# A change to a kernel

A Trainium2 kernel in raw Bass. Each change is traced through the code before it is run; then its result is given, and at the end why.

## The inputs

The reference program's inputs, by name, type and shape:

~~~text
L0_attn_hidden_states: float32 [8, 512, 128]
L0_attn_rel_pos: float32 [1]
L0_attn_Wq: float32 [128, 128]
L0_attn_Wk: float32 [128, 128]
L0_attn_Wv: float32 [128, 128]
L0_attn_Wo: float32 [128, 128]
L0_ffn_fast_b: float32 [16, 16]
L0_ffn_w_fc: float32 [512, 128]
L0_ffn_w_proj: float32 [128, 512]
L0_ffn_u: float32 [512, 16]
L0_ffn_v: float32 [16, 128]
L0_ffn_gate: float32 []
~~~

## The kernel

This version passes the check below.

~~~python
from contextlib import ExitStack
import numpy as np
import concourse.bass as bass
from concourse import mybir
F32 = mybir.dt.float32
F32R = mybir.dt.float32r
ALU = mybir.AluOpType
ACT = mybir.ActivationFunctionType
P = 128
D = 128
H = 8
DK = D // H
SEQ = 512
NB = 8
TOK = NB * SEQ
CH = 64
NCH = SEQ // CH
NT = SEQ // P
FF = 512
NF = FF // P
RANK = 16
EPS = 1e-5
MIN_SCALE = 1e-5
HEADS_IN_GROUP = 2
NG = H // HEADS_IN_GROUP
GW = HEADS_IN_GROUP * DK
DVE_HEADS = 4
C_IDENT = 0
C_QTAB = C_IDENT + P
C_VTAB = C_QTAB + SEQ
C_BLOCK = C_VTAB + NT * H
C_CAUSAL = C_BLOCK + P
C_ROWS = C_CAUSAL + CH
C_ALL = C_ROWS + H
def constants():
    gamma = 1.0 - 2.0 ** (-5.0 - np.arange(H, dtype=np.float64))
    place = np.arange(SEQ)
    c = np.zeros((P, C_ALL), np.float64)
    c[:, C_IDENT:C_IDENT + P] = np.eye(P)
    head = np.arange(P) // DK
    c[:, C_QTAB:C_QTAB + SEQ] = gamma[head][:, None] ** (place + 1) * DK ** -0.5
    inverse = gamma[None, :] ** -(place[:, None] + 1.0)
    c[:, C_VTAB:C_VTAB + NT * H] = inverse.reshape(NT, P, H).transpose(1, 0, 2).reshape(P, NT * H)
    c[:, C_BLOCK:C_BLOCK + P] = head[:, None] == head[None, :]
    c[:, C_CAUSAL:C_CAUSAL + CH] = np.arange(CH)[None, :] >= (np.arange(P) % CH)[:, None]
    c[:, C_ROWS:C_ROWS + H] = head[:, None] == np.arange(H)[None, :]
    return c.astype(np.float32)
class Batch:
    def __init__(self, half, parity):
        self.half, self.parity = half, parity
        self.index = half * 2 + parity
    def next(self):
        return Batch(self.half, 1) if self.parity == 0 else Batch(self.half + 1, 0)
    def count(self, per_batch, k):
        return self.index * per_batch + k
def over_batches(engine, body):
    with engine.Fori(0, NB // 2 - 1) as half:
        for parity in range(2):
            body(Batch(half, parity), True)
    body(Batch(NB // 2 - 1, 0), True)
    body(Batch(NB // 2 - 1, 1), False)
def build(nc, x_tok, x_feat, qkv_weights, ffn_weights, rank_weights, const, out_feat):
    with ExitStack() as ctx:
        def sb(name, shape, dt=F32):
            return ctx.enter_context(nc.sbuf_tensor(name, shape, dt))
        def pb(name, shape):
            return ctx.enter_context(nc.psum_tensor(name, shape, F32))
        def sem(name):
            return ctx.enter_context(nc.semaphore(name))
        cst = sb("cst", [P, C_ALL])
        ident = cst[:, C_IDENT:C_IDENT + P]
        q_table = cst[:, C_QTAB:C_QTAB + SEQ]
        v_table = cst[:, C_VTAB:C_VTAB + NT * H].rearrange("p (t g s) -> p t g s", t=NT, s=HEADS_IN_GROUP)
        block_mask = cst[:, C_BLOCK:C_BLOCK + P]
        causal = cst[:, C_CAUSAL:C_CAUSAL + CH]
        head_rows = cst[:, C_ROWS:C_ROWS + H]
        wqkv = sb("wqkv", [P, 3, D])
        wqkv_hi = sb("wqkv_hi", [P, 3, D], F32R)
        wqkv_lo = sb("wqkv_lo", [P, 3, D], F32R)
        ffn_in = sb("ffn_in", [P, NF * D + FF + D])
        fc_in = ffn_in[:, 0:NF * D].rearrange("p (t d) -> p t d", d=D)
        proj_in = ffn_in[:, NF * D:NF * D + FF]
        wo_in = ffn_in[:, NF * D + FF:]
        wo_scaled = sb("wo_scaled", [P, D])
        wo = sb("wo", [P, D])
        fc_above = sb("fc_above", [P, NF, D])
        fc_below = sb("fc_below", [P, NF, D])
        fc_scaled = sb("fc_scaled", [P, NF, D])
        fc_t = sb("fc_t", [P, FF])
        w1 = sb("w1", [P, FF])
        w1_hi = sb("w1_hi", [P, FF], F32R)
        w1_lo = sb("w1_lo", [P, FF], F32R)
        proj_below = sb("proj_below", [P, FF])
        proj_tern = sb("proj_tern", [P, FF])
        w2 = sb("w2", [P, NF, D], F32R)
        absolute = sb("absolute", [P, FF])
        rank_in = sb("rank_in", [RANK, RANK + FF + D + 1])
        fb_in = rank_in[:, 0:RANK]
        u_in = rank_in[:, RANK:RANK + FF]
        v_in = rank_in[:, RANK + FF:RANK + FF + D]
        gate_in = rank_in[:, RANK + FF + D:]
        fbv = sb("fbv", [RANK, D])
        sums = sb("sums", [P, NF + 1])
        scale = sb("scale", [P, NF + 1])
        half_scale = sb("half_scale", [P, NF + 1])
        neg_half = sb("neg_half", [P, NF + 1])
        inv_scale2 = sb("inv_scale2", [P, 1])
        x_in = [sb(f"x_in{p}", [P, NT, D]) for p in range(2)]
        resid = sb("resid", [P, TOK])
        stats = sb("stats", [P, NT, 6])
        mean_var = sb("mean_var", [P, NT, 2])
        var_eps = sb("var_eps", [P, NT])
        std = sb("std", [P, NT])
        rstd0 = sb("rstd0", [P, NT])
        newton = sb("newton", [P, NT])
        newton2 = sb("newton2", [P, NT])
        rstd = sb("rstd", [P, NT])
        xn = sb("xn", [P, NT, D])
        xn_hi = sb("xn_hi", [P, SEQ], F32R)
        xn_lo = sb("xn_lo", [P, SEQ], F32R)
        q_dec = [sb(f"q_dec{p}", [P, SEQ]) for p in range(2)]
        q_exp = sb("q_exp", [P, H, SEQ])
        k_feat = sb("k_feat", [P, SEQ])
        k_tok = [sb(f"k_tok{p}", [P, NT, D]) for p in range(2)]
        v_pad = [sb(f"v_pad{p}", [P, NT, NG, HEADS_IN_GROUP * GW]) for p in range(2)]
        scores = sb("scores", [P, NT, H, CH])
        state = [sb(f"state{p}", [P, D]) for p in range(2)]
        o_feat = sb("o_feat", [P, NT, 2, CH])
        relu = [sb(f"relu{p}", [P, SEQ]) for p in range(2)]
        square = sb("square", [P, NF, SEQ])
        sq_hi = sb("sq_hi", [P, NF, SEQ], F32R)
        sq_lo = sb("sq_lo", [P, NF, SEQ], F32R)
        ps_score = [pb(f"ps_score{p}", [P, H * CH]) for p in range(2)]
        ps_work = [pb(f"ps_work{p}", [P, SEQ]) for p in range(2)]
        ps_state = pb("ps_state", [P, SEQ])
        ps_o = [pb(f"ps_o{p}", [P, SEQ]) for p in range(2)]
        ps_y = pb("ps_y", [P, SEQ])
        consts_in, x_loaded = sem("consts_in"), [sem(f"x_loaded{p}") for p in range(2)]
        wqkv_in, ffn_loaded, rank_loaded = sem("wqkv_in"), sem("ffn_loaded"), sem("rank_loaded")
        resid_loaded, out_stored = sem("resid_loaded"), sem("out_stored")
        zeroed, wqkv_rounded, wqkv_split = sem("zeroed"), sem("wqkv_rounded"), sem("wqkv_split")
        abs_summed, scale_step, fc_step = sem("abs_summed"), sem("scale_step"), sem("fc_step")
        fbv_done, fbv_gated, low_rank_done = sem("fbv_done"), sem("fbv_gated"), sem("low_rank_done")
        tern_ready, weights_turned = sem("tern_ready"), sem("weights_turned")
        weights_copied, w1_step, w1_split = sem("weights_copied"), sem("w1_step"), sem("w1_split")
        ln_step, var_ready, std_ready = sem("ln_step"), sem("var_ready"), sem("std_ready")
        rstd_ready, xn_ready = sem("rstd_ready"), sem("xn_ready")
        xt_done, xn_hi_ready, xn_lo_ready = sem("xt_done"), sem("xn_hi_ready"), sem("xn_lo_ready")
        q_done, k_done, vk_done = sem("q_done"), sem("k_done"), sem("vk_done")
        q_ready, k_ready, vk_ready = sem("q_ready"), sem("k_ready"), sem("vk_ready")
        q_heads_dve, q_heads_act = sem("q_heads_dve"), sem("q_heads_act")
        scores_done, scores_ready = sem("scores_done"), sem("scores_ready")
        state_done, state_ready = sem("state_done"), sem("state_ready")
        o_done, o_ready = sem("o_done"), sem("o_ready")
        h_done, relu_ready, square_ready = sem("h_done"), sem("relu_ready"), sem("square_ready")
        hi_ready, lo_ready = sem("hi_ready"), sem("lo_ready")
        y_done, result_ready = sem("y_done"), sem("result_ready")
        x_rows = x_tok.rearrange("(n t p) d -> p n t d", t=NT, p=P)
        def v_slots(v):
            return v.rearrange("p t g (s e) -> p t g s e", e=DK)[:, :, :, 0:4:3, :]
        block = ctx.enter_context(nc.Block())
        @block.sync
        def _(sync):
            sync.dma_start(x_in[0][:], x_rows[:, 0]).then_inc(x_loaded[0], 16)
            sync.dma_start(ffn_in[:], ffn_weights).then_inc(ffn_loaded, 16)
            sync.dma_start(cst[:], const).then_inc(consts_in, 16)
            sync.dma_start(x_in[1][:], x_rows[:, 1]).then_inc(x_loaded[1], 16)
            sync.dma_start(rank_in[:], rank_weights).then_inc(rank_loaded, 16)
            sync.dma_start(resid[:], x_feat).then_inc(resid_loaded, 16)
            def body(b, load_ahead):
                if load_ahead:
                    sync.wait_ge(xn_ready, b.count(1, 1))
                    src = x_tok[bass.ds((b.index + 2) * SEQ, SEQ), :].rearrange("(t p) d -> p t d", p=P)
                    sync.dma_start(x_in[b.parity][:], src).then_inc(x_loaded[b.parity], 16)
                sync.wait_ge(result_ready, b.count(1, 1))
                cols = bass.ds(b.index * SEQ, SEQ)
                sync.dma_start(out_feat[:, cols], resid[:, cols]).then_inc(out_stored, 16)
            with sync.Fori(0, NB // 2 - 1) as half:
                for parity in range(2):
                    body(Batch(half, parity), True)
            for parity in range(2):
                body(Batch(NB // 2 - 1, parity), False)
            sync.wait_ge(out_stored, 16 * NB)
        @block.gpsimd
        def _(pool):
            for p in range(2):
                nc.gpsimd.memset(v_pad[p][:], 0.0).then_inc(zeroed, 1)
            def body(b, has_next):
                for f in range(NF):
                    pool.wait_ge(hi_ready, b.count(NF, f + 1))
                    nc.gpsimd.tensor_tensor(sq_lo[:, f, :], square[:, f, :], sq_hi[:, f, :].bitcast(F32),
                                            ALU.subtract).then_inc(lo_ready, 1)
            over_batches(pool, body)
        @block.scalar
        def _(act):
            act.dma_start(wqkv[:], qkv_weights).then_inc(wqkv_in, 16)
            def root(b):
                act.wait_ge(var_ready, b.count(1, 1))
                nc.scalar.activation(std[:], var_eps[:], ACT.Sqrt).then_inc(std_ready, 1)
            def round_xn(b):
                act.wait_ge(xt_done, b.count(1, 1))
                nc.scalar.activation(xn_hi[:], ps_work[0][:], ACT.Copy).then_inc(xn_hi_ready, 1)
            def copy_k(b):
                act.wait_ge(k_done, b.count(1, 1))
                nc.scalar.activation(k_feat[:], ps_work[0][:], ACT.Copy).then_inc(k_ready, 1)
            def spread_q(b):
                act.wait_ge(q_ready, b.count(1, 1))
                for h in range(DVE_HEADS, H):
                    ins = nc.scalar.activation(q_exp[:, h, :], q_dec[b.parity][:], ACT.Copy,
                                               scale=head_rows[:, h:h + 1])
                ins.then_inc(q_heads_act, 1)
            first = Batch(0, 0)
            root(first)
            act.wait_ge(ffn_loaded, 16)
            for t in range(NF):
                nc.scalar.activation(absolute[:, t * D:(t + 1) * D], fc_in[:, t, :], ACT.Abs,
                                     accum_out=sums[:, t:t + 1]).then_inc(abs_summed, 1)
            act.wait_ge(wqkv_in, 16)
            nc.scalar.activation(wqkv_hi[:], wqkv[:], ACT.Copy).then_inc(wqkv_rounded, 1)
            round_xn(first)
            act.wait_ge(abs_summed, NF)
            nc.scalar.activation(absolute[:], proj_in, ACT.Abs,
                                 accum_out=sums[:, NF:NF + 1]).then_inc(abs_summed, 1)
            act.wait_ge(consts_in, 16)
            spread_q(first)
            copy_k(first)
            act.wait_ge(weights_turned, 1)
            nc.scalar.activation(fc_t[:], ps_o[0][:], ACT.Copy).then_inc(weights_copied, 1)
            act.wait_ge(weights_turned, 2)
            nc.scalar.activation(w2[:], ps_state[:].rearrange("p (t d) -> p t d", d=D),
                                 ACT.Copy).then_inc(weights_copied, 1)
            act.wait_ge(weights_turned, 3)
            nc.scalar.activation(wo[:], ps_y[:, 0:D], ACT.Copy).then_inc(weights_copied, 1)
            def take_relu(b, f):
                act.wait_ge(h_done, b.count(NF, f + 1))
                nc.scalar.activation(relu[f % 2][:], ps_work[f % 2][:], ACT.Relu).then_inc(relu_ready, 1)
            def take_square(b, f):
                act.wait_ge(relu_ready, b.count(NF, f + 1))
                nc.scalar.activation(square[:, f, :], relu[f % 2][:], ACT.Square).then_inc(square_ready, 1)
            def body(b, has_next):
                nxt = b.next()
                take_relu(b, 0)
                take_square(b, 0)
                if has_next:
                    root(nxt)
                take_relu(b, 1)
                take_square(b, 1)
                take_relu(b, 2)
                take_square(b, 2)
                take_relu(b, 3)
                if has_next:
                    round_xn(nxt)
                take_square(b, 3)
                if has_next:
                    spread_q(nxt)
                    copy_k(nxt)
                for side in range(2):
                    act.wait_ge(o_done, b.count(2, side + 1))
                    nc.scalar.activation(o_feat[:, :, side, :],
                                         ps_o[side][:, 0:NT * CH].rearrange("p (t c) -> p t c", c=CH),
                                         ACT.Copy).then_inc(o_ready, 1)
            over_batches(act, body)
        @block.vector
        def _(dve):
            LN_STEPS = 5
            def statistics(b):
                dve.wait_ge(x_loaded[b.parity], (b.half + 1) * 16)
                for t in range(NT):
                    ins = nc.vector.bn_stats(stats[:, t, :], x_in[b.parity][:, t, :])
                ins.then_inc(ln_step, 1)
            def variance(b):
                for t in range(NT):
                    ins = nc.vector.bn_aggr(mean_var[:, t, :], stats[:, t, :])
                ins.then_inc(ln_step, 1)
                dve.wait_ge(ln_step, b.count(LN_STEPS, 2))
                nc.vector.tensor_scalar(var_eps[:], mean_var[:, :, 1], EPS, None, ALU.add).then_inc(var_ready, 1)
            def inverse_root(b, step):
                if step == 0:
                    dve.wait_ge(std_ready, b.count(1, 1))
                    nc.vector.reciprocal(rstd0[:], std[:]).then_inc(ln_step, 1)
                elif step == 1:
                    dve.wait_ge(ln_step, b.count(LN_STEPS, 3))
                    nc.vector.tensor_tensor(newton[:], rstd0[:], var_eps[:], ALU.mult).then_inc(ln_step, 1)
                elif step == 2:
                    dve.wait_ge(ln_step, b.count(LN_STEPS, 4))
                    nc.vector.scalar_tensor_tensor(out=newton2[:], in0=newton[:], scalar=-0.5, in1=rstd0[:],
                                                   op0=ALU.mult, op1=ALU.mult).then_inc(ln_step, 1)
                else:
                    dve.wait_ge(ln_step, b.count(LN_STEPS, 5))
                    nc.vector.scalar_tensor_tensor(out=rstd[:], in0=newton2[:], scalar=1.5, in1=rstd0[:],
                                                   op0=ALU.add, op1=ALU.mult).then_inc(rstd_ready, 1)
            def normalise(b):
                dve.wait_ge(rstd_ready, b.count(1, 1))
                for t in range(NT):
                    ins = nc.vector.tensor_scalar(xn[:, t, :], x_in[b.parity][:, t, :], mean_var[:, t, 0:1],
                                                  rstd[:, t:t + 1], ALU.subtract, ALU.mult)
                ins.then_inc(xn_ready, 1)
            def low_xn(b):
                dve.wait_ge(xn_hi_ready, b.count(1, 1))
                nc.vector.tensor_tensor(xn_lo[:], ps_work[0][:], xn_hi[:].bitcast(F32),
                                        ALU.subtract).then_inc(xn_lo_ready, 1)
            def decay_q(b):
                dve.wait_ge(q_done, b.count(1, 1))
                nc.vector.tensor_tensor(q_dec[b.parity][:], ps_work[1][:], q_table,
                                        ALU.mult).then_inc(q_ready, 1)
            def spread_q(b):
                dve.wait_ge(q_ready, b.count(1, 1))
                for h in range(DVE_HEADS):
                    ins = nc.vector.tensor_scalar(q_exp[:, h, :], q_dec[b.parity][:],
                                                  head_rows[:, h:h + 1], None, ALU.mult)
                ins.then_inc(q_heads_dve, 1)
            def take_vk(b, side):
                dve.wait_ge(vk_done, b.count(2, side + 1))
                bank = ps_work[1 - side][:].rearrange("p (t w) -> p t w", t=2)
                tiles = slice(2 * side, 2 * side + 2)
                for t in range(2):
                    tile = 2 * side + t
                    nc.vector.tensor_tensor(
                        v_slots(v_pad[b.parity][:])[:, tile],
                        bank[:, t, 0:D].rearrange("p (g s e) -> p g s e", s=HEADS_IN_GROUP, e=DK),
                        v_table[:, tile].unsqueeze(3).broadcast_to([P, NG, HEADS_IN_GROUP, DK]), ALU.mult)
                nc.vector.tensor_copy(k_tok[b.parity][:, tiles, :], bank[:, :, D:2 * D]).then_inc(vk_ready, 1)
            def mask_scores(b, pair):
                dve.wait_ge(scores_done, b.count(NT, pair + 1))
                nc.vector.tensor_tensor(
                    scores[:, pair], ps_score[pair % 2][:].rearrange("p (h i) -> p h i", h=H),
                    causal.unsqueeze(1).broadcast_to([P, H, CH]), ALU.mult).then_inc(scores_ready, 1)
            def take_state(b, c):
                dve.wait_ge(state_done, b.count(NCH - 1, c))
                nc.vector.tensor_tensor(state[c % 2][:], ps_state[:, 0:D], block_mask,
                                        ALU.mult).then_inc(state_ready, 1)
            def high_square(b, f):
                dve.wait_ge(square_ready, b.count(NF, f + 1))
                nc.vector.tensor_copy(sq_hi[:, f, :], square[:, f, :]).then_inc(hi_ready, 1)
            def finish(b):
                dve.wait_ge(y_done, b.count(1, 1))
                cols = bass.ds(b.index * SEQ, SEQ)
                nc.vector.scalar_tensor_tensor(out=resid[:, cols], in0=ps_y[:], scalar=scale[:, NF:NF + 1],
                                               in1=resid[:, cols], op0=ALU.mult,
                                               op1=ALU.add).then_inc(result_ready, 1)
            first = Batch(0, 0)
            statistics(first)
            dve.wait_ge(ln_step, 1)
            variance(first)
            for step in range(4):
                inverse_root(first, step)
            normalise(first)
            dve.wait_ge(abs_summed, NF)
            nc.vector.tensor_scalar(scale[:, 0:NF], sums[:, 0:NF], 1.0 / D, MIN_SCALE, ALU.mult,
                                    ALU.max).then_inc(scale_step, 1)
            dve.wait_ge(scale_step, 1)
            nc.vector.tensor_scalar(half_scale[:, 0:NF], scale[:, 0:NF], 0.5, None, ALU.mult)
            nc.vector.tensor_scalar(neg_half[:, 0:NF], scale[:, 0:NF], -0.5, None, ALU.mult).then_inc(scale_step, 1)
            dve.wait_ge(wqkv_rounded, 1)
            nc.vector.tensor_tensor(wqkv_lo[:], wqkv[:], wqkv_hi[:].bitcast(F32),
                                    ALU.subtract).then_inc(wqkv_split, 1)
            dve.wait_ge(scale_step, 2)
            def ternary_fc(t):
                nc.vector.tensor_scalar(fc_above[:, t, :], fc_in[:, t, :], half_scale[:, t:t + 1],
                                        scale[:, t:t + 1], ALU.is_gt, ALU.mult)
                return nc.vector.tensor_scalar(fc_below[:, t, :], fc_in[:, t, :], neg_half[:, t:t + 1],
                                               scale[:, t:t + 1], ALU.is_lt, ALU.mult)
            ternary_fc(0)
            low_xn(first)
            ternary_fc(1)
            ternary_fc(2)
            ternary_fc(3).then_inc(fc_step, 1)
            dve.wait_ge(consts_in, 16)
            decay_q(first)
            dve.wait_ge(fc_step, 1)
            nc.vector.tensor_tensor(fc_scaled[:], fc_above[:], fc_below[:], ALU.subtract).then_inc(tern_ready, 1)
            spread_q(first)
            dve.wait_ge(fbv_done, 1)
            nc.vector.tensor_scalar(fbv[:], ps_y[0:RANK, 0:D], gate_in, None, ALU.mult).then_inc(fbv_gated, 1)
            dve.wait_ge(zeroed, 2)
            take_vk(first, 0)
            dve.wait_ge(weights_copied, 1)
            dve.wait_ge(low_rank_done, 1)
            nc.vector.tensor_tensor(w1[:], ps_o[1][:], fc_t[:], ALU.add).then_inc(w1_step, 1)
            take_vk(first, 1)
            dve.wait_ge(w1_step, 1)
            nc.vector.tensor_copy(w1_hi[:], w1[:]).then_inc(w1_step, 1)
            dve.wait_ge(w1_step, 2)
            nc.vector.tensor_tensor(w1_lo[:], w1[:], w1_hi[:].bitcast(F32), ALU.subtract).then_inc(w1_split, 1)
            dve.wait_ge(abs_summed, NF + 1)
            nc.vector.tensor_scalar(scale[:, NF:], sums[:, NF:], 1.0 / FF, MIN_SCALE, ALU.mult,
                                    ALU.max).then_inc(scale_step, 1)
            dve.wait_ge(scale_step, 3)
            nc.vector.tensor_scalar(half_scale[:, NF:], scale[:, NF:], 0.5, None, ALU.mult)
            nc.vector.tensor_scalar(neg_half[:, NF:], scale[:, NF:], -0.5, None, ALU.mult)
            nc.vector.reciprocal(inv_scale2[:], scale[:, NF:]).then_inc(scale_step, 1)
            dve.wait_ge(scale_step, 4)
            nc.vector.tensor_scalar(wo_scaled[:], wo_in, inv_scale2[:], None, ALU.mult)
            nc.vector.tensor_scalar(proj_below[:], proj_in, neg_half[:, NF:], None, ALU.is_lt).then_inc(fc_step, 1)
            dve.wait_ge(fc_step, 2)
            nc.vector.scalar_tensor_tensor(out=proj_tern[:], in0=proj_in, scalar=half_scale[:, NF:],
                                           in1=proj_below[:], op0=ALU.is_gt,
                                           op1=ALU.subtract).then_inc(tern_ready, 1)
            dve.wait_ge(resid_loaded, 16)
            def body(b, has_next):
                nxt = b.next()
                def norm_step(step):
                    if has_next:
                        inverse_root(nxt, step)
                if has_next:
                    statistics(nxt)
                    dve.wait_ge(ln_step, nxt.count(LN_STEPS, 1))
                mask_scores(b, 0)
                if has_next:
                    variance(nxt)
                mask_scores(b, 1)
                take_state(b, 1)
                high_square(b, 0)
                norm_step(0)
                high_square(b, 1)
                norm_step(1)
                mask_scores(b, 2)
                norm_step(2)
                mask_scores(b, 3)
                norm_step(3)
                high_square(b, 2)
                if has_next:
                    normalise(nxt)
                take_state(b, 2)
                high_square(b, 3)
                if has_next:
                    low_xn(nxt)
                take_state(b, 3)
                if has_next:
                    decay_q(nxt)
                take_state(b, 4)
                if has_next:
                    spread_q(nxt)
                take_state(b, 5)
                if has_next:
                    take_vk(nxt, 0)
                take_state(b, 6)
                if has_next:
                    take_vk(nxt, 1)
                take_state(b, 7)
                finish(b)
            over_batches(dve, body)
        @block.tensor
        def _(pe):
            mm = nc.tensor.matmul
            def turn_xn(b, after=None):
                pe.wait_ge(xn_ready, b.count(1, 1))
                if after is not None:
                    pe.wait_ge(relu_ready, after.count(NF, 3))
                for t in range(NT):
                    ins = nc.tensor.transpose(ps_work[0][:, t * P:(t + 1) * P], xn[:, t, :], ident)
                ins.then_inc(xt_done, 1)
            def three_terms(out, w_hi, w_lo, x_hi, x_lo):
                mm(out, w_hi, x_hi, start=True, stop=False)
                mm(out, w_hi, x_lo, start=False, stop=False)
                return mm(out, w_lo, x_hi, start=False, stop=True)
            def project_q(b, after=None):
                pe.wait_ge(xn_hi_ready, b.count(1, 1))
                pe.wait_ge(xn_lo_ready, b.count(1, 1))
                if after is not None:
                    pe.wait_ge(relu_ready, after.count(NF, 4))
                three_terms(ps_work[1][:], wqkv_hi[:, 0, :], wqkv_lo[:, 0, :], xn_hi[:], xn_lo[:]).then_inc(q_done, 1)
            def project_k(b):
                three_terms(ps_work[0][:], wqkv_hi[:, 1, :], wqkv_lo[:, 1, :], xn_hi[:], xn_lo[:]).then_inc(k_done, 1)
            def project_vk(b, side):
                pe.wait_ge(q_ready if side == 0 else k_ready, b.count(1, 1))
                for t in range(2):
                    toks = slice((2 * side + t) * P, (2 * side + t + 1) * P)
                    out = ps_work[1 - side][:, t * 2 * D:(t + 1) * 2 * D]
                    vk_hi, vk_lo = wqkv_hi[:, 2:0:-1, :], wqkv_lo[:, 2:0:-1, :]
                    mm(out, xn_hi[:, toks], vk_hi, start=True, stop=False)
                    mm(out, xn_hi[:, toks], vk_lo, start=False, stop=False)
                    ins = mm(out, xn_lo[:, toks], vk_hi, start=False, stop=True)
                ins.then_inc(vk_done, 1)
            def score(b, pair):
                if pair == 0:
                    pe.wait_ge(k_ready, b.count(1, 1))
                    pe.wait_ge(q_heads_dve, b.count(1, 1))
                    pe.wait_ge(q_heads_act, b.count(1, 1))
                if pair >= 2:
                    pe.wait_ge(scores_ready, b.count(NT, pair - 1))
                for side in range(2):
                    toks = slice((2 * pair + side) * CH, (2 * pair + side + 1) * CH)
                    ins = mm(ps_score[pair % 2][side * CH:(side + 1) * CH, :], k_feat[:, toks],
                             q_exp[:, :, toks], start=True, stop=True)
                ins.then_inc(scores_done, 1)
            def hidden(b, f):
                if f == 0:
                    pe.wait_ge(vk_ready, b.count(2, 2))
                    pe.wait_ge(w1_split, 1)
                if f >= 2:
                    pe.wait_ge(relu_ready, b.count(NF, f - 1))
                cols = slice(f * P, (f + 1) * P)
                three_terms(ps_work[f % 2][:], w1_hi[:, cols], w1_lo[:, cols], xn_hi[:], xn_lo[:]).then_inc(h_done, 1)
            def chunk(b, c):
                pair, side = c // 2, c % 2
                rows = slice(side * CH, (side + 1) * CH)
                cols = slice(pair * CH, (pair + 1) * CH)
                if c == 0:
                    pe.wait_ge(vk_ready, b.count(2, 2))
                if side == 0:
                    pe.wait_ge(scores_ready, b.count(NT, pair + 1))
                if c > 0:
                    pe.wait_ge(state_ready, b.count(NCH - 1, c))
                if c < NCH - 1:
                    mm(ps_state[:, 0:D], k_tok[b.parity][rows, pair, :],
                       v_slots(v_pad[b.parity][:])[rows, pair], start=(c == 0), stop=True,
                       skip_group_check=True).then_inc(state_done, 1)
                if c > 0:
                    mm(ps_o[side][:, cols], state[c % 2][:],
                       q_dec[b.parity][:, c * CH:(c + 1) * CH], start=True, stop=False)
                for s in range(HEADS_IN_GROUP):
                    for g in range(NG):
                        ins = mm(ps_o[side][g * GW:(g + 1) * GW, cols],
                                 v_pad[b.parity][rows, pair, g, s * GW:(s + 1) * GW],
                                 scores[rows, pair, g * HEADS_IN_GROUP + s, :],
                                 start=(c == 0 and s == 0), stop=(s == HEADS_IN_GROUP - 1))
                if c >= NCH - 2:
                    ins.then_inc(o_done, 1)
            def second_product(b, tiles):
                for f in tiles:
                    pe.wait_ge(hi_ready, b.count(NF, f + 1))
                    mm(ps_y[:], w2[:, f, :], sq_hi[:, f, :], start=(f == 0), stop=False)
                    pe.wait_ge(lo_ready, b.count(NF, f + 1))
                    mm(ps_y[:], w2[:, f, :], sq_lo[:, f, :], start=False, stop=False)
            def output_product(b):
                pe.wait_ge(o_ready, b.count(2, 2))
                mm(ps_y[:], wo[:], o_feat[:].rearrange("p t s c -> p (t s c)"), start=False,
                   stop=True).then_inc(y_done, 1)
            first = Batch(0, 0)
            pe.wait_ge(consts_in, 16)
            turn_xn(first)
            pe.wait_ge(rank_loaded, 16)
            mm(ps_y[0:RANK, 0:D], fb_in, v_in, start=True, stop=True).then_inc(fbv_done, 1)
            pe.wait_ge(wqkv_split, 1)
            project_q(first)
            project_k(first)
            pe.wait_ge(tern_ready, 1)
            for t in range(NF):
                ins = nc.tensor.transpose(ps_o[0][:, t * P:(t + 1) * P], fc_scaled[:, t, :], ident)
            ins.then_inc(weights_turned, 1)
            project_vk(first, 0)
            pe.wait_ge(fbv_gated, 1)
            mm(ps_o[1][:], fbv[:], u_in, start=True, stop=True).then_inc(low_rank_done, 1)
            project_vk(first, 1)
            pe.wait_ge(tern_ready, 2)
            for t in range(NF):
                ins = nc.tensor.transpose(ps_state[:, t * P:(t + 1) * P], proj_tern[:, t * P:(t + 1) * P], ident)
            ins.then_inc(weights_turned, 1)
            nc.tensor.transpose(ps_y[:, 0:D], wo_scaled[:], ident).then_inc(weights_turned, 1)
            def body(b, has_next):
                nxt = b.next()
                score(b, 0)
                hidden(b, 0)
                score(b, 1)
                hidden(b, 1)
                pe.wait_ge(weights_copied, 3)
                chunk(b, 0)
                score(b, 2)
                hidden(b, 2)
                score(b, 3)
                hidden(b, 3)
                if has_next:
                    turn_xn(nxt, b)
                chunk(b, 1)
                chunk(b, 2)
                if has_next:
                    project_q(nxt, b)
                chunk(b, 3)
                if has_next:
                    project_k(nxt)
                chunk(b, 4)
                if has_next:
                    project_vk(nxt, 0)
                chunk(b, 5)
                if has_next:
                    project_vk(nxt, 1)
                chunk(b, 6)
                second_product(b, range(0, 2))
                chunk(b, 7)
                second_product(b, range(2, NF))
                output_product(b)
            over_batches(pe, body)
def kernel(L0_attn_hidden_states, L0_attn_rel_pos, L0_attn_Wq, L0_attn_Wk, L0_attn_Wv, L0_attn_Wo,
           L0_ffn_fast_b, L0_ffn_w_fc, L0_ffn_w_proj, L0_ffn_u, L0_ffn_v, L0_ffn_gate):
    import concourse.bacc as bacc
    from concourse.bass_utils import run_bass_kernel_spmd
    x = np.asarray(L0_attn_hidden_states).reshape(TOK, D)
    w_fc = np.asarray(L0_ffn_w_fc).reshape(NF, P, D).transpose(1, 0, 2).reshape(P, NF * D)
    gate = np.broadcast_to(np.asarray(L0_ffn_gate).reshape(1, 1), (RANK, 1))
    arrays = {
        "x_tok": x,
        "x_feat": x.T,
        "qkv_weights": np.stack([np.asarray(w) for w in (L0_attn_Wq, L0_attn_Wk, L0_attn_Wv)], axis=1),
        "ffn_weights": np.concatenate([w_fc, np.asarray(L0_ffn_w_proj), np.asarray(L0_attn_Wo).T], axis=1),
        "rank_weights": np.concatenate([np.asarray(L0_ffn_fast_b).T, np.asarray(L0_ffn_u).T,
                                        np.asarray(L0_ffn_v), gate], axis=1),
        "const": constants(),
    }
    arrays = {name: np.ascontiguousarray(a) for name, a in arrays.items()}
    nc = bacc.Bacc("TRN2", target_bir_lowering=False, num_devices=1)
    args = [nc.dram_tensor(name, a.shape, mybir.dt.from_np(a.dtype), kind="ExternalInput").ap()
            for name, a in arrays.items()]
    out = nc.dram_tensor("out_feat", (D, TOK), F32, kind="ExternalOutput").ap()
    build(nc, *args, out)
    r = run_bass_kernel_spmd(nc, [arrays], core_ids=[0])
    got = np.asarray(r.results[0]["out_feat"])
    return np.ascontiguousarray(got.T).reshape(NB, SEQ, D)
~~~

## The check

Each version is built for the chip and then run in the instruction-level simulator with its race detector on. The run must end, and the outputs must be finite and agree with the reference within bounds. A version can fail by a data race, a semaphore race, a deadlock, NaN or inf, wrong values, a read of memory that it has not written, or a refusal by the build. The simulator fills memory that was never written with NaN and refuses most reads of bytes that still belong to an earlier tile. The race detector takes semaphore waits and drains, with what follows from them, as order. Queue order serves between TensorE's matmuls and transposes, except in the row-tile case below; on another engine it does not order a compute instruction's write after an earlier compute instruction's read, whatever the distance. It also counts as data races, when nothing orders them, two engines on one PSUM bank and 32-partition quadrant, reads included; two matmuls from different row tiles of one tiling mode into one bank and quadrant; and two Pool instructions in which different Q7 cores both read or both write the same 16 partitions, the cores being counted from each operand's start partition. A wait on an engine's compute instruction covers its earlier compute instructions. Most reads of SBUF or PSUM bytes last written under another tensor's name are refused, padding included.

## Change 1, to the kernel above

~~~diff
--- before.py
+++ after.py
@@ -56,9 +56,9 @@
 def over_batches(engine, body):
     with engine.Fori(0, NB // 2 - 1) as half:
         for parity in range(2):
-            body(Batch(half, parity), True)
-    body(Batch(NB // 2 - 1, 0), True)
-    body(Batch(NB // 2 - 1, 1), False)
+            body(Batch(half, parity), 2)
+    body(Batch(NB // 2 - 1, 0), 1)
+    body(Batch(NB // 2 - 1, 1), 0)
 def build(nc, x_tok, x_feat, qkv_weights, ffn_weights, rank_weights, const, out_feat):
     with ExitStack() as ctx:
         def sb(name, shape, dt=F32):
@@ -119,8 +119,8 @@
         xn_hi = sb("xn_hi", [P, SEQ], F32R)
         xn_lo = sb("xn_lo", [P, SEQ], F32R)
         q_dec = [sb(f"q_dec{p}", [P, SEQ]) for p in range(2)]
-        q_exp = sb("q_exp", [P, H, SEQ])
-        k_feat = sb("k_feat", [P, SEQ])
+        q_exp = [sb(f"q_exp{p}", [P, H, SEQ]) for p in range(2)]
+        k_feat = [sb(f"k_feat{p}", [P, SEQ]) for p in range(2)]
         k_tok = [sb(f"k_tok{p}", [P, NT, D]) for p in range(2)]
         v_pad = [sb(f"v_pad{p}", [P, NT, NG, HEADS_IN_GROUP * GW]) for p in range(2)]
         scores = sb("scores", [P, NT, H, CH])
@@ -167,25 +167,29 @@
             sync.dma_start(x_in[1][:], x_rows[:, 1]).then_inc(x_loaded[1], 16)
             sync.dma_start(rank_in[:], rank_weights).then_inc(rank_loaded, 16)
             sync.dma_start(resid[:], x_feat).then_inc(resid_loaded, 16)
-            def body(b, load_ahead):
-                if load_ahead:
-                    sync.wait_ge(xn_ready, b.count(1, 1))
-                    src = x_tok[bass.ds((b.index + 2) * SEQ, SEQ), :].rearrange("(t p) d -> p t d", p=P)
-                    sync.dma_start(x_in[b.parity][:], src).then_inc(x_loaded[b.parity], 16)
+            def load_x(b, into):
+                sync.wait_ge(xn_ready, b.index - 1)
+                src = x_tok[bass.ds(b.index * SEQ, SEQ), :].rearrange("(t p) d -> p t d", p=P)
+                sync.dma_start(x_in[into][:], src).then_inc(x_loaded[into], 16)
+            def store(b):
                 sync.wait_ge(result_ready, b.count(1, 1))
                 cols = bass.ds(b.index * SEQ, SEQ)
                 sync.dma_start(out_feat[:, cols], resid[:, cols]).then_inc(out_stored, 16)
-            with sync.Fori(0, NB // 2 - 1) as half:
+            for parity in range(2):
+                load_x(Batch(1, parity), parity)
+            with sync.Fori(0, NB // 2 - 2) as half:
                 for parity in range(2):
-                    body(Batch(half, parity), True)
-            for parity in range(2):
-                body(Batch(NB // 2 - 1, parity), False)
+                    load_x(Batch(half + 2, parity), parity)
+                    store(Batch(half, parity))
+            with sync.Fori(NB // 2 - 2, NB // 2) as half:
+                for parity in range(2):
+                    store(Batch(half, parity))
             sync.wait_ge(out_stored, 16 * NB)
         @block.gpsimd
         def _(pool):
             for p in range(2):
                 nc.gpsimd.memset(v_pad[p][:], 0.0).then_inc(zeroed, 1)
-            def body(b, has_next):
+            def body(b, later):
                 for f in range(NF):
                     pool.wait_ge(hi_ready, b.count(NF, f + 1))
                     nc.gpsimd.tensor_tensor(sq_lo[:, f, :], square[:, f, :], sq_hi[:, f, :].bitcast(F32),
@@ -202,11 +206,11 @@
                 nc.scalar.activation(xn_hi[:], ps_work[0][:], ACT.Copy).then_inc(xn_hi_ready, 1)
             def copy_k(b):
                 act.wait_ge(k_done, b.count(1, 1))
-                nc.scalar.activation(k_feat[:], ps_work[0][:], ACT.Copy).then_inc(k_ready, 1)
+                nc.scalar.activation(k_feat[b.parity][:], ps_work[0][:], ACT.Copy).then_inc(k_ready, 1)
             def spread_q(b):
                 act.wait_ge(q_ready, b.count(1, 1))
                 for h in range(DVE_HEADS, H):
-                    ins = nc.scalar.activation(q_exp[:, h, :], q_dec[b.parity][:], ACT.Copy,
+                    ins = nc.scalar.activation(q_exp[b.parity][:, h, :], q_dec[b.parity][:], ACT.Copy,
                                                scale=head_rows[:, h:h + 1])
                 ins.then_inc(q_heads_act, 1)
             first = Batch(0, 0)
@@ -224,6 +228,7 @@
             act.wait_ge(consts_in, 16)
             spread_q(first)
             copy_k(first)
+            root(first.next())
             act.wait_ge(weights_turned, 1)
             nc.scalar.activation(fc_t[:], ps_o[0][:], ACT.Copy).then_inc(weights_copied, 1)
             act.wait_ge(weights_turned, 2)
@@ -237,21 +242,21 @@
             def take_square(b, f):
                 act.wait_ge(relu_ready, b.count(NF, f + 1))
                 nc.scalar.activation(square[:, f, :], relu[f % 2][:], ACT.Square).then_inc(square_ready, 1)
-            def body(b, has_next):
-                nxt = b.next()
+            def body(b, later):
+                nxt, ahead = b.next(), b.next().next()
                 take_relu(b, 0)
                 take_square(b, 0)
-                if has_next:
-                    root(nxt)
+                if later > 1:
+                    root(ahead)
                 take_relu(b, 1)
                 take_square(b, 1)
                 take_relu(b, 2)
                 take_square(b, 2)
                 take_relu(b, 3)
-                if has_next:
+                if later > 0:
                     round_xn(nxt)
                 take_square(b, 3)
-                if has_next:
+                if later > 0:
                     spread_q(nxt)
                     copy_k(nxt)
                 for side in range(2):
@@ -303,10 +308,10 @@
                 dve.wait_ge(q_done, b.count(1, 1))
                 nc.vector.tensor_tensor(q_dec[b.parity][:], ps_work[1][:], q_table,
                                         ALU.mult).then_inc(q_ready, 1)
-            def spread_q(b):
+            def spread_q(b, part):
                 dve.wait_ge(q_ready, b.count(1, 1))
-                for h in range(DVE_HEADS):
-                    ins = nc.vector.tensor_scalar(q_exp[:, h, :], q_dec[b.parity][:],
+                for h in range(part * DVE_HEADS // 2, (part + 1) * DVE_HEADS // 2):
+                    ins = nc.vector.tensor_scalar(q_exp[b.parity][:, h, :], q_dec[b.parity][:],
                                                   head_rows[:, h:h + 1], None, ALU.mult)
                 ins.then_inc(q_heads_dve, 1)
             def take_vk(b, side):
@@ -362,14 +367,18 @@
                                                scale[:, t:t + 1], ALU.is_lt, ALU.mult)
             ternary_fc(0)
             low_xn(first)
+            statistics(first.next())
             ternary_fc(1)
             ternary_fc(2)
             ternary_fc(3).then_inc(fc_step, 1)
+            dve.wait_ge(ln_step, first.next().count(LN_STEPS, 1))
+            variance(first.next())
             dve.wait_ge(consts_in, 16)
             decay_q(first)
             dve.wait_ge(fc_step, 1)
             nc.vector.tensor_tensor(fc_scaled[:], fc_above[:], fc_below[:], ALU.subtract).then_inc(tern_ready, 1)
-            spread_q(first)
+            spread_q(first, 0)
+            spread_q(first, 1)
             dve.wait_ge(fbv_done, 1)
             nc.vector.tensor_scalar(fbv[:], ps_y[0:RANK, 0:D], gate_in, None, ALU.mult).then_inc(fbv_gated, 1)
             dve.wait_ge(zeroed, 2)
@@ -396,48 +405,54 @@
             nc.vector.scalar_tensor_tensor(out=proj_tern[:], in0=proj_in, scalar=half_scale[:, NF:],
                                            in1=proj_below[:], op0=ALU.is_gt,
                                            op1=ALU.subtract).then_inc(tern_ready, 1)
+            for step in range(4):
+                inverse_root(first.next(), step)
+            normalise(first.next())
             dve.wait_ge(resid_loaded, 16)
-            def body(b, has_next):
-                nxt = b.next()
-                def norm_step(step):
-                    if has_next:
-                        inverse_root(nxt, step)
-                if has_next:
-                    statistics(nxt)
-                    dve.wait_ge(ln_step, nxt.count(LN_STEPS, 1))
+            def body(b, later):
+                nxt, ahead = b.next(), b.next().next()
+                if later > 1:
+                    statistics(ahead)
+                    dve.wait_ge(ln_step, ahead.count(LN_STEPS, 1))
                 mask_scores(b, 0)
-                if has_next:
-                    variance(nxt)
+                if later > 1:
+                    variance(ahead)
                 mask_scores(b, 1)
+                high_square(b, 0)
                 take_state(b, 1)
-                high_square(b, 0)
-                norm_step(0)
+                if later > 1:
+                    inverse_root(ahead, 0)
                 high_square(b, 1)
-                norm_step(1)
+                if later > 1:
+                    inverse_root(ahead, 1)
+                take_state(b, 2)
+                if later > 1:
+                    inverse_root(ahead, 2)
+                high_square(b, 2)
+                if later > 1:
+                    inverse_root(ahead, 3)
+                take_state(b, 3)
+                if later > 0:
+                    low_xn(nxt)
+                high_square(b, 3)
                 mask_scores(b, 2)
-                norm_step(2)
-                mask_scores(b, 3)
-                norm_step(3)
-                high_square(b, 2)
-                if has_next:
-                    normalise(nxt)
-                take_state(b, 2)
-                high_square(b, 3)
-                if has_next:
-                    low_xn(nxt)
-                take_state(b, 3)
-                if has_next:
+                if later > 0:
                     decay_q(nxt)
                 take_state(b, 4)
-                if has_next:
-                    spread_q(nxt)
+                if later > 0:
+                    spread_q(nxt, 0)
                 take_state(b, 5)
-                if has_next:
+                if later > 0:
+                    spread_q(nxt, 1)
+                mask_scores(b, 3)
+                if later > 0:
                     take_vk(nxt, 0)
                 take_state(b, 6)
-                if has_next:
+                if later > 0:
                     take_vk(nxt, 1)
                 take_state(b, 7)
+                if later > 1:
+                    normalise(ahead)
                 finish(b)
             over_batches(dve, body)
         @block.tensor
@@ -475,14 +490,14 @@
             def score(b, pair):
                 if pair == 0:
                     pe.wait_ge(k_ready, b.count(1, 1))
-                    pe.wait_ge(q_heads_dve, b.count(1, 1))
+                    pe.wait_ge(q_heads_dve, b.count(2, 2))
                     pe.wait_ge(q_heads_act, b.count(1, 1))
                 if pair >= 2:
                     pe.wait_ge(scores_ready, b.count(NT, pair - 1))
                 for side in range(2):
                     toks = slice((2 * pair + side) * CH, (2 * pair + side + 1) * CH)
-                    ins = mm(ps_score[pair % 2][side * CH:(side + 1) * CH, :], k_feat[:, toks],
-                             q_exp[:, :, toks], start=True, stop=True)
+                    ins = mm(ps_score[pair % 2][side * CH:(side + 1) * CH, :], k_feat[b.parity][:, toks],
+                             q_exp[b.parity][:, :, toks], start=True, stop=True)
                 ins.then_inc(scores_done, 1)
             def hidden(b, f):
                 if f == 0:
@@ -548,32 +563,32 @@
                 ins = nc.tensor.transpose(ps_state[:, t * P:(t + 1) * P], proj_tern[:, t * P:(t + 1) * P], ident)
             ins.then_inc(weights_turned, 1)
             nc.tensor.transpose(ps_y[:, 0:D], wo_scaled[:], ident).then_inc(weights_turned, 1)
-            def body(b, has_next):
-                nxt = b.next()
+            def body(b, later):
+                nxt, ahead = b.next(), b.next().next()
                 score(b, 0)
                 hidden(b, 0)
                 score(b, 1)
                 hidden(b, 1)
                 pe.wait_ge(weights_copied, 3)
                 chunk(b, 0)
+                hidden(b, 2)
+                chunk(b, 1)
+                hidden(b, 3)
+                if later > 0:
+                    turn_xn(nxt, b)
+                chunk(b, 2)
                 score(b, 2)
-                hidden(b, 2)
-                score(b, 3)
-                hidden(b, 3)
-                if has_next:
-                    turn_xn(nxt, b)
-                chunk(b, 1)
-                chunk(b, 2)
-                if has_next:
+                if later > 0:
                     project_q(nxt, b)
                 chunk(b, 3)
-                if has_next:
+                if later > 0:
                     project_k(nxt)
                 chunk(b, 4)
-                if has_next:
+                score(b, 3)
+                if later > 0:
                     project_vk(nxt, 0)
                 chunk(b, 5)
-                if has_next:
+                if later > 0:
                     project_vk(nxt, 1)
                 chunk(b, 6)
                 second_product(b, range(0, 2))
~~~

### Trace

1. Hunks in order.
- `over_batches` passes 2 / 1 / 0 instead of a flag.
- `q_exp` and `k_feat` become pairs indexed by parity.
- Sync: `load_x` waits `xn_ready >= index - 1`. Two loads precede the loops, the loops are 0..1 and 2..3, and stores are split out.
- Pool: a parameter is renamed.
- ACT: `copy_k` and `spread_q` write the parity buffers. `root(first.next())` joins the prologue and `root(ahead)` the body.
- DVE: `spread_q` has two parts. The prologue gains batch 1's statistics, variance, inverse root and normalise; the body works on `ahead` and is reordered.
- PE: `score` waits `q_heads_dve` at `count(2, 2)` and reads the parity buffers. `score(b, 2)`, `score(b, 3)` and the `hidden` calls move.

2. Trips. The loop gives batches 0..5 with later=2, so `ahead` is 2..7. Batch 6 has later=1 and nxt 7; batch 7 has 0. Batches 0 and 1 are normalised in the prologue, so every batch is normalised once. `Batch(half,1).next().next()` is `(half+1,1)`, which is right.

3. Sync. Batch 2 loads at `xn_ready >= 1`, batch 3 at 2. Loop half=0: load 4 (needs 3), store 0, load 5 (needs 4), store 1. Half=1: load 6 (5), store 2, load 7 (6), store 3. Then stores 4..7, and 16*8 is awaited. Batch j overwrites the buffer of j-2, and `xn_ready >= j-1` means normalise of j-2 is complete; its statistics reads are earlier on DVE. Can sync block DVE? Body 3 needs load 5, which needs `xn_ready` 4 (end of body 1) and store 0. Body 5 needs load 7, which needs 6 (end of body 3) and store 2. All lie in the past of the need. `x_loaded[p]` never has two DMAs in flight on one semaphore, because the former load was consumed before `xn_ready` rose; 16, 32, 48, 64 match `(half + 1) * 16`.

4. `ln_step`. Batch 0 gives 5, statistics(1) 6, variance 7 (waited as `count(5, 2)` = 7), inverse root 8, 9, 10. Body 0: statistics(2) 11, wait 11. The order of batches stays monotone. `var_ready` and `std_ready` rise once a batch.

5. `mean_var` is single. Does `variance(ahead)` in body b+1 overwrite it while `normalise` at the end of body b still reads? DVE queue order would not serve. But `dve.wait_ge(ln_step, ahead.count(LN_STEPS, 1))` waits on the statistics instruction issued after that normalise, and it covers earlier DVE work. The same wait covers `stats`, `var_eps`, `rstd`, `rstd0` and `newton`. In the prologue `first.next().count(LN_STEPS, 1)` does so for normalise(0). ACT's read of `var_eps` is covered by `std_ready` of the batch before. `std`, rewritten by `root`, is covered by `var_ready`, later than the former reciprocal on DVE.

6. `xn` is single. normalise(ahead) at the end of body b writes over what turn_xn(nxt) reads. DVE's `low_xn(nxt)` waited `xn_hi_ready`, which follows `xt_done`. So the transpose reads are over. In the prologue low_xn(0) precedes normalise(1). `turn_xn(nxt)` in body b waits `xn_ready >= b+2`, met by normalise(b+1) before body b starts. Good on both sides.

7. `q_exp[parity]`, `k_feat[parity]`. Writes for nxt hit the buffers of b-1. DVE passed `mask_scores(b-1, 3)`, hence PE's last score of b-1. ACT writes after `q_ready(nxt)` or `k_done(nxt)`, both later than that. score(b, 2) and score(b, 3) now run after the nxt projections, but nxt writes the other parity. Heads 0,1 and 2,3 from parts 0 and 1, 4..7 from ACT: all eight are written. Two increments a batch against `count(2, 2)` agree.

8. `ps_score`. score(b,2) waits `scores_ready` at 4b+1 and score(b,3) at 4b+2, the masks of pairs 0 and 1. Does score(b+1, 1) run over `mask_scores(b, 3)`, which now follows `spread_q(nxt, 1)`, so that `q_heads_dve` no longer covers it? PE's `chunk(b, 6)` waits `scores_ready` at 4b+4, closing this. `scores[:, pair]` is rewritten only after `scores_done(b+1)`, later on PE than the chunks of b.

9. Waiting cycle, middle body, DVE order against PE:
- mask 0 and mask 1 need score 0 and 1.
- hs0 needs square 0, from hidden 0.
- state 1 needs chunk 0, which needs mask 0.
- inverse step 0 needs `root(ahead)`, which needs variance, already issued.
- hs1 needs hidden 1.
- state 2 needs chunk 1, after hidden 2 (relu 0) and state 1.
- hs2 needs hidden 2.
- state 3 needs chunk 2, after hidden 3 (relu 1) and turn_xn (relu 2, `xn_ready`), with state 2 and mask 1.
- low_xn needs round_xn, after relu 3.
- hs3 needs square 3.
- mask 2 needs score 2, right after chunk 2.
- decay_q needs project_q, which needs low_xn.
- state 4 needs chunk 3, which needs state 3.
- state 5 needs chunk 4, which needs mask 2 and state 4.
- mask 3 needs score 3, after chunk 4.
- take_vk 0 needs `q_ready`.
- state 6 needs chunk 5, which needs state 5.
- take_vk 1 needs `k_ready` from ACT, which only needs `q_ready` and `k_done`.
- state 7 needs chunk 6, which needs mask 3 and state 6.

Every arrow points backwards. In the prologue ACT's root(1) needs variance(1), issued before decay_q(first), and nothing there depends on it early. No cycle.

10. PSUM work banks. hidden 2 waits relu 0, turn_xn relu 2, project_q relu 3 plus `xn_lo_ready`, so project_k may overwrite bank 0. project_vk waits `q_ready` / `k_ready`. hidden(b+1, 0) waits `vk_ready`. `ps_state` and `ps_o` keep `state_ready` and `o_ready`. The two row tiles that write `ps_state` in successive chunks are parted by `state_ready`, itself after `state_done`. `ps_y`: finish(b) reads it before DVE's masks of b+1, which PE awaits in chunk(b+1, 0).

11. Other single buffers. `xn_hi`/`xn_lo` are rewritten after turn_xn(nxt), which follows hidden 3, their last reader. `relu[0]` for f=2: the wait in `take_square(b, 1)` covers square 0. `square` and `sq_hi` are protected by the previous second_product's `lo_ready`, before `h_done` of b+1. `q_dec[nxt.parity]` is rewritten after `q_done(nxt)`, past all chunks of b-1.

12. Space: `q_exp` adds 16 KiB and `k_feat` 2 KiB a partition. A sum of all tensors gives about 156 KiB, and the Trainium skill's page on SBUF leaves about 208 KiB usable. New operands have the old shapes, dtypes and engines.

13. Weighing: no fault found. The riskiest new access is the `mean_var` rewrite soon after the moved normalise, closed by `dve.wait_ge(ln_step, ahead.count(LN_STEPS, 1))`. Next is `ps_score[1]`, closed by the wait in chunk 6. The forecast is a pass.

Verdict before the run: it passes the check (chance of passing: 91 in 100).

### Result

The version passed the check.

## Why change 1 passed

A near version failed with a data race:

~~~text
RaceCondition: Single-core race (core 0)
READ(q_exp) without proper synchronization with prior op WRITE(q_exp) which is DVE instruction #97, but this READ is only synchronized with DVE instructions through #96.
Prior Instruction I-617 : DVE TensorScalarPtr wait:S[q_ready]>=R[DVE_tmp_600] out=[dt.float32@q_exp_set:[[4096, 128], [1, 512]]] in=[dt.float32@q_dec1_set:[[512, 128], [1, 512]], dt.float32@cst_set+864:[[872, 128], [1, 1]]] op0=AluOpType.mult reverse0=False op1=AluOpType.bypass reverse1=False apply_transpose=False is_tensor_scalar_addr=False is_scalar_tensor_tensor=False is_tensor_tensor_scan=False negate_second_output=False 
[cut]
~~~

From that version to this one:

~~~diff
--- before.py
+++ after.py
@@ -120,6 +120,6 @@
         xn_lo = sb("xn_lo", [P, SEQ], F32R)
         q_dec = [sb(f"q_dec{p}", [P, SEQ]) for p in range(2)]
-        q_exp = sb("q_exp", [P, H, SEQ])
-        k_feat = sb("k_feat", [P, SEQ])
+        q_exp = [sb(f"q_exp{p}", [P, H, SEQ]) for p in range(2)]
+        k_feat = [sb(f"k_feat{p}", [P, SEQ]) for p in range(2)]
         k_tok = [sb(f"k_tok{p}", [P, NT, D]) for p in range(2)]
         v_pad = [sb(f"v_pad{p}", [P, NT, NG, HEADS_IN_GROUP * GW]) for p in range(2)]
@@ -207,9 +207,9 @@
             def copy_k(b):
                 act.wait_ge(k_done, b.count(1, 1))
-                nc.scalar.activation(k_feat[:], ps_work[0][:], ACT.Copy).then_inc(k_ready, 1)
+                nc.scalar.activation(k_feat[b.parity][:], ps_work[0][:], ACT.Copy).then_inc(k_ready, 1)
             def spread_q(b):
                 act.wait_ge(q_ready, b.count(1, 1))
                 for h in range(DVE_HEADS, H):
-                    ins = nc.scalar.activation(q_exp[:, h, :], q_dec[b.parity][:], ACT.Copy,
+                    ins = nc.scalar.activation(q_exp[b.parity][:, h, :], q_dec[b.parity][:], ACT.Copy,
                                                scale=head_rows[:, h:h + 1])
                 ins.then_inc(q_heads_act, 1)
@@ -312,5 +312,5 @@
                 dve.wait_ge(q_ready, b.count(1, 1))
                 for h in range(part * DVE_HEADS // 2, (part + 1) * DVE_HEADS // 2):
-                    ins = nc.vector.tensor_scalar(q_exp[:, h, :], q_dec[b.parity][:],
+                    ins = nc.vector.tensor_scalar(q_exp[b.parity][:, h, :], q_dec[b.parity][:],
                                                   head_rows[:, h:h + 1], None, ALU.mult)
                 ins.then_inc(q_heads_dve, 1)
@@ -497,6 +497,6 @@
                 for side in range(2):
                     toks = slice((2 * pair + side) * CH, (2 * pair + side + 1) * CH)
-                    ins = mm(ps_score[pair % 2][side * CH:(side + 1) * CH, :], k_feat[:, toks],
-                             q_exp[:, :, toks], start=True, stop=True)
+                    ins = mm(ps_score[pair % 2][side * CH:(side + 1) * CH, :], k_feat[b.parity][:, toks],
+                             q_exp[b.parity][:, :, toks], start=True, stop=True)
                 ins.then_inc(scores_done, 1)
             def hidden(b, f):
~~~

The risky move is `score(b, 3)`. PE now issues it after `project_q(nxt, b)`, `project_k(nxt)` and `chunk(b, 4)`. DVE, right after `take_state(b, 4)`, runs `spread_q(nxt, 0)`, and ACT runs `spread_q(nxt)` and `copy_k(nxt)`. No wait makes these writes follow batch b's last score.

The lines `q_exp = [sb(f"q_exp{p}", ...` and `k_feat = [sb(f"k_feat{p}", ...`, indexed by `b.parity` at every write and read, send the next batch's data to the other buffer.

The near version kept one buffer. Its message gives a write (I-617) of `q_exp` at head 0 from `q_dec1`, so batch parity 1. The PE read is ordered with DVE only through #96, and the write is #97. The cut text does not name the reader. It is likely `score` of the even batch, pair 3, whose preceding `chunk(b, 4)` waits for the `take_state` just before that write. A single `k_feat` has the same exposure to `copy_k(nxt)`; no message shows that.

Reuse after two batches holds, because DVE passes `mask_scores(b-1, 3)` before writing that parity again. The rule, from the check and the message, is that a read and a write on different engines need an order by semaphore. Engines are independent processors in the Trainium skill's overview, so the near version's race could give wrong values on a chip (not run).

The trace in hindsight. The forecast was right. Step 7 decided it: parity buffers, plus DVE having passed `mask_scores(b-1, 3)`.

Step 7 is false in "`score(b, 2)` and `score(b, 3)` now run after the nxt projections": PE issues `score(b, 2)` before `project_q(nxt, b)`; only `score(b, 3)` follows the q and k projections.

Step 5 is false in "The same wait covers `stats`": that wait stands after `statistics(ahead)` has written `stats`. The earlier `dve.wait_ge(ln_step, b.count(LN_STEPS, 2))` in `variance` covers its reads.

Step 13 ranked `mean_var` riskiest, while the near run failed at `q_exp`. The space sum recounts to 159,512 bytes, about 156 KiB. The pass settles the simulated order; it shows nothing about a chip.

To carry over. When a reader is moved later in one engine's stream, past the producer of the next batch's input, check each buffer it reads for the next batch's write: either a wait orders that write after the read, or the buffer needs a second copy indexed by parity at every access.
